# A change to a kernel

A Trainium2 kernel in raw Bass. Each change is traced through the code before it is run; then its result is given, and at the end why.

## The inputs

The reference program's inputs, by name, type and shape:

~~~text
x: float32 [4, 256, 256]
ctx_2048: float32 [4, 256, 256]
g_xattn: float32 [2]
g_ffn: float32 [2]
L0_xattn_w: float32 [256]
L0_xattn_u: float32 [256]
L0_ffn_w_gate: float32 [1024, 256]
L0_ffn_w_up: float32 [1024, 256]
L0_ffn_w_down: float32 [256, 1024]
L1_xattn_Wq: float32 [256, 256]
L1_xattn_Wk: float32 [256, 256]
L1_xattn_Wv: float32 [256, 256]
L1_ffn_gate_w: float32 [64, 256]
L1_ffn_gu_w: float32 [64, 128, 256]
L1_ffn_dp_w: float32 [64, 256, 64]
L1_ffn_sh_gate_w: float32 [64, 256]
L1_ffn_sh_up_w: float32 [64, 256]
L1_ffn_sh_down_w: float32 [256, 64]
L1_ffn_sh_gate1_w: float32 [1, 256]
~~~

## The kernel

This version passes the check below. Parts that the changes do not touch are left out, as marked.

~~~python
from contextlib import ExitStack
import numpy as np
import concourse.bass as bass
from concourse import mybir
F32 = mybir.dt.float32
F16 = mybir.dt.float16
BF16 = mybir.dt.bfloat16
ALU = mybir.AluOpType
ACT = mybir.ActivationFunctionType
AX = mybir.AxisListType
P = 128
B, S, D = 4, 256, 256
NT = B * S
TT = NT // P
HT = TT // 2
HALF = NT // 2
DK = D // P
INNER = 1024
KI = INNER // P
HEADS, HD = 32, 8
GROUPS = HEADS // 4
E, EI = 64, 64
PAIRS = E // 2 + 1
TOPK = 8
LN_EPS = 1e-5
Q_EPS = 1e-5
RMS_EPS = 1e-6
MAGIC = 12582912.0
NEG = -1e38
EXP_LN = "natural_log_exp_and_others"
ACT_SCALE = 16.0
W_SCALE = 64.0
UNSCALE = 1.0 / (ACT_SCALE * W_SCALE)
SEL_VALUE = 2.0 ** -6
DOWN_UNSCALE = 1.0 / (ACT_SCALE * W_SCALE * SEL_VALUE * W_SCALE)
def bass_flamingo(nc, x_in, ctxT_in, wkv_in, g_in, ffn_in, proj_in, gate_in, gu_in, dp_in,
                  identf_in, identh_in, sel_in, selS_in, out):
    with ExitStack() as stack:
        def sb(name, shape, dt=F32):
            return stack.enter_context(nc.sbuf_tensor(name, shape, dt))
        def sem(name):
            return stack.enter_context(nc.semaphore(name))
# ... lines 43 to 61 left out
        KT = sb("KT", [P, GROUPS, NT], F16)
# ... lines 63 to 79 left out
        def cut(region, start, words):
            return region[:, start:start + words]
        kT = cut(regA, 0, DK * NT).rearrange("p (h t) -> p h t", h=DK)
        fst = [cut(regA, 2048, 2048), cut(regA, 4096, 2048), cut(regB, 6144, 2048)]
        CH = 2 * S
# ... lines 85 to 89 left out
        QT = cut(regA, 0, 4096).bitcast(F16).rearrange("p (g t) -> p g t", g=GROUPS)
        sel = cut(regA, 4096, 2048).bitcast(F16)
        NE = 4
        Ex = cut(regA, 6144, NE * 1024).rearrange("p (b j n) -> p b j n", b=NE, j=2)
        NO = 3
# ... lines 95 to 100 left out
        LG = cut(regB, 0, 320).rearrange("p (t e) -> p t e", t=HT)
# ... lines 102 to 104 left out
        WHL = cut(regB, 1088, 256).bitcast(F16).rearrange("p (t e) -> p t e", t=HT)
        SHL = cut(regB, 1344, 4).bitcast(F16).rearrange("p (t e) -> p t e", t=HT)
        oat = cut(regB, 1536, 256)
        NW = 4
        PW = 2 * DK * P + D
# ... lines 110 to 112 left out
        WT = cut(regB, 8192, 512).bitcast(F16)
        ST = cut(regB, 8704, 512).bitcast(F16)
        YN = cut(regB, 0, 2048).rearrange("p (h t) -> p h t", h=DK)
# ... lines 116 to 142 left out
        ps = stack.enter_context(nc.psum_tensor("ps", [P, 8 * 512], F32))
        def bank(i, n=1):
            return ps[:, 512 * i:512 * (i + n)]
# ... lines 146 to 174 left out
        y_turned = sem("y_turned")
        x1_done = sem("x1_done")
        qs_ready = sem("qs_ready")
        xz_ready = sem("xz_ready")
# ... lines 179 to 191 left out
        sq_ready = sem("sq_ready")
        proj_read = sem("proj_read")
        sq_read = sem("sq_read")
        kn_ready = sem("kn_ready")
        repH = sem("repH")
        repL = sem("repL")
        rep_turned = sem("rep_turned")
        qk_ready = sem("qk_ready")
        hH_ready = sem("hH_ready")
        hL_ready = sem("hL_ready")
        score_done = sem("score_done")
        prob_ready = sem("prob_ready")
        pv_done = sem("pv_done")
        oT_ready = sem("oT_ready")
        o_turned = sem("o_turned")
        x3_done = sem("x3_done")
        logit_done = sem("logit_done")
        LG_ready = sem("LG_ready")
        ex_ready = sem("ex_ready")
        W_ready = sem("W_ready")
        W_turned = sem("W_turned")
        WT_ready = sem("WT_ready")
        mwH_ready = sem("mwH_ready")
        mwL_ready = sem("mwL_ready")
        egu_done = sem("egu_done")
        esilu_done = sem("esilu_done")
        et_done = sem("et_done")
        wb_done = sem("wb_done")
        inter_ready = sem("inter_ready")
        inH_ready = sem("inH_ready")
        inL_ready = sem("inL_ready")
        edown_done = sem("edown_done")
        acc_read = sem("acc_read")
        acc_turned = sem("acc_turned")
        out_ready = sem("out_ready")
        out_done = sem("out_done")
        x_rows = x_in.rearrange("(t p) d -> p t d", p=P)
        out_rows = out.rearrange("(t p) d -> p t d", p=P)
        CHUNKS = [(p, 0) for p in range(NW)] + [(p, 1) for p in range(NW)]
        CHUNKS += [(p, h) for p in range(NW, PAIRS - NW) for h in range(2)]
        CHUNKS += [(p, 0) for p in range(PAIRS - NW, PAIRS)] + [(p, 1) for p in range(PAIRS - NW, PAIRS)]
        NCH = len(CHUNKS)
        LAST_USE = [max(c for c in range(NCH) if CHUNKS[c][0] == p) for p in range(PAIRS)]
        FIRST_DONE = max(c for c in range(NCH) if CHUNKS[c][1] == 0)
        NORM_TILES = [(0, 4), (4, 8), (0, 4), (0, 4), (4, 8), (4, 6), (6, 8), (0, 4), (4, 8)]
        FORMER = {2: 0, 3: 2, 4: 1, 5: 4, 6: 4, 7: 3, 8: 6}
        FFN_NORMS = (2, 4)
        SPLIT_NORMS = (3, 5, 6, 7, 8)
        def normed_rows(q):
            return sum(b - a for i, (a, b) in enumerate(NORM_TILES[:q]) if i not in FFN_NORMS)
        def halves_before(q):
            return DK * SPLIT_NORMS.index(q)
        ROW_RUNS = [(0, 4), (4, 8), (8, 12), (12, 14), (14, 16)]
        BESIDE = {
            0: [("gate", 4)], 1: [("up", 4)], 2.5: [("turn_hidden", 4)], 3: [("down", 4)],
            3.5: [("gate", 5)], 4.5: [("up", 5)], 6: [("turn_hidden", 5)], 6.5: [("down", 5), ("stats", 5)],
            7: [("norm", 5)], 7.5: [("turn", 5)], 8.5: [("project", 12)], 9: [("project", 13), ("rows", 3)],
            9.5: [("gate", 6)], 10: [("split", 12)], 10.5: [("up", 6), ("split", 13)],
            12: [("turn_hidden", 6)], 12.5: [("down", 6), ("turn_rows", 12)], 13.5: [("turn_rows", 13)],
            14: [("gate", 7)], 15: [("up", 7)], 16.5: [("turn_hidden", 7)], 17: [("down", 7), ("stats", 6)],
            17.5: [("norm", 6)], 18: [("turn", 6)], 19: [("project", 14)], 19.5: [("project", 15)],
            20: [("rows", 4), ("heads_out", 0)], 20.5: [("split", 14), ("split", 15)],
            21: [("turn_rows", 14)], 21.5: [("turn_rows", 15)], 22: [("heads_out", 1)], 23: [("heads_out", 2)],
            24: [("heads_out", 3), ("stats", 7)], 25: [("norm", 7)], 25.5: [("turn", 7)], 26.5: [("logits", 0)],
            27: [("weigh", 0)], 28: [("turn_weights", 0)], 29: [("heads_out", 4)], 30: [("heads_out", 5)],
        }
        BESIDE_EXPERTS = {
            0: [("heads_out", 7), ("stats", 8)], 1: [("norm", 8)], 2: [("turn", 8)], 3: [("logits", 1)],
            4: [("weigh", 1), ("turn_weights", 1)],
        }
        NG = B * GROUPS
        block = stack.enter_context(nc.Block())
        @block.sync
        def _(sp):
            for i in range(2):
                sp.dma_start(x[:, HT * i:HT * (i + 1), :], x_rows[:, HT * i:HT * (i + 1), :]).then_inc(ld_x[i], 16)
                if i == 0:
                    sp.dma_start(identf[:, :], identf_in).then_inc(ld_const, 16)
                    sp.dma_start(wkv[:, :, :], wkv_in).then_inc(ld_const, 16)
                    sp.dma_start(gates[:, :], g_in).then_inc(ld_const, 16)
                    sp.dma_start(identh[:, :], identh_in).then_inc(ld_const, 16)
                    sp.dma_start(selS[:, :], selS_in).then_inc(ld_const, 16)
            for i in range(3):
                sp.dma_start(fst[i], ffn_in[:, i, :]).then_inc(ld_ffn[i], 16)
                if i == 1:
                    sp.dma_start(ctxT[:, :, :], ctxT_in).then_inc(ld_ctx, 16)
            sp.dma_start(proj[:, :, :], proj_in).then_inc(ld_proj, 16)
            sp.dma_start(gate[:, :, :], gate_in).then_inc(ld_proj, 16)
            sp.wait_ge(fw_ready, 3)
            sp.dma_start(sel[:, :], sel_in).then_inc(ld_sel, 16)
            sp.wait_ge(x2_done, TT)
            for p in range(PAIRS):
# ... lines 284 to 293 left out
        def _(pool):
            def clamp(m):
                pool.wait_ge(fz_ready, m + 1)
                nc.gpsimd.tensor_scalar(fst[m], fst[m], MAGIC + 1.0, MAGIC - 1.0,
                                        ALU.min, ALU.max).then_inc(fclamped, 1)
            def differences(c):
                h, s = c // 2, c % 2
                O = st["O"][:, s]
# ... lines 302 to 316 left out
        def _(act):
            done = [0]
            def post(ins):
                done[0] += 1
                ins.then_inc(a_ord, 1)
            def settle():
                act.wait_ge(a_ord, done[0])
            event = [0]
            def first_root(n):
                e = event[0]
                event[0] += 1
                act.wait_ge(var_ready, e + 1)
                post(nc.scalar.activation(lnv[:, 0:n], ve[:, e % 2, 0:n], ACT.Ln))
                settle()
                nc.scalar.activation(root[:, e % 2, 0:n], lnv[:, 0:n], ACT.Exp, scale=-0.5).then_inc(root_ready, 1)
                act.wait_ge(root_ready, e + 1)
            def abs_sum(m):
                act.wait_ge(ld_ffn[m], 16)
                nc.scalar.activation(cut(regB, 0, 2048), fst[m], ACT.Abs,
                                     accum_out=asum[:, m:m + 1]).then_inc(abs_done, 1)
                act.wait_ge(abs_done, m + 1)
            def to_integers(m):
                act.wait_ge(ws_ready, 1)
                nc.scalar.activation(fst[m], fst[m], ACT.Identity, bias=magic[:, 0:1],
                                     scale=rws[:, m:m + 1]).then_inc(fz_ready, 1)
            def drop_magic(m):
                act.wait_ge(fclamped, m + 1)
                nc.scalar.activation(fw[:, 2048 * m:2048 * (m + 1)], fst[m], ACT.Identity,
                                     bias=magic[:, 1:2]).then_inc(fw_ready, 1)
            def exponentials(c):
                s = c % 2
                for i, (n, b) in enumerate((("A2", wkv[:, 0, s:s + 1]), ("E2", 0.0), ("A", 0.0), ("E", wkv[:, 1, s:s + 1]))):
                    act.wait_ge(diff_done, 4 * c + i + 1)
                    nc.scalar.activation(wk[n][:, s, :], wk[n][:, s, :], ACT.Exp, bias=b).then_inc(exp_done, 1)
            def reciprocal_guess(c):
                s = c % 2
                act.wait_ge(den_ready, c + 1)
                post(nc.scalar.activation(wk["A"][:, s, :], wk["EV"][:, s, :], ACT.Ln))
                settle()
                nc.scalar.activation(wk["A"][:, s, :], wk["A"][:, s, :], ACT.Exp, scale=-1.0).then_inc(recip_ready, 1)
            def project(n, src):
                j = n % HT
                act.wait_ge(proj_done, n + 1)
                if n >= HT:
                    act.wait_ge(repL, n - HT + 1)
                post(nc.scalar.activation(kc[:, j, :], src[:, 0:D], ACT.Copy, scale=UNSCALE))
                if n >= 2:
                    act.wait_ge(sq_read, n - 1)
                nc.scalar.activation(sq[:, n % 2, :], src[:, 0:D], ACT.Square, scale=UNSCALE).then_inc(sq_ready, 1)
                if n < TT:
                    post(nc.scalar.activation(vaug[:, n, :, 0:HD],
                                              src[:, D:2 * D].rearrange("p (h d) -> p h d", h=HEADS),
                                              ACT.Copy, scale=UNSCALE))
                settle()
                act.wait_ge(sq_ready, n + 1)
                nc.scalar.nop().then_inc(proj_read, 1)
            def split(n):
                act.wait_ge(kn_ready, n + 1)
                if n >= 2:
                    act.wait_ge(rep_turned, n - 1)
                keys = n < TT
                dst = rep[:, n % 2, :, 0:4:2, :] if keys else rep[:, n % 2, :, 0:2, :]
                src = kc[:, n % HT, :].rearrange("p (h d) -> p h d", h=HEADS).unsqueeze(2).broadcast_to([P, HEADS, 2, HD])
                nc.scalar.copy(dst, src).then_inc(repH, 1)
            def high_halves(q, b0):
                a, b = NORM_TILES[q]
                act.wait_ge(xn_turned, q + 1)
                for k in range(DK):
                    nc.scalar.copy(hH[:, k, a * P:b * P], bank(b0 + k)[:, 0:(b - a) * P]).then_inc(hH_ready, 1)
            def tokens_to_integers(h):
                for j in range(HT):
                    t = h * HT + j
                    act.wait_ge(qs_ready, h + 1)
                    nc.scalar.activation(xn[:, t, :], xn[:, t, :], ACT.Identity,
                                         bias=magic[:, 0:1], scale=rqs[:, t:t + 1]).then_inc(xz_ready, 1)
            def turned_integers(h, b0):
                act.wait_ge(xn_turned, FFN_NORMS[h] + 1)
                for k in range(DK):
                    nc.scalar.activation(xq[:, k, h * HALF:(h + 1) * HALF], bank(b0 + k), ACT.Identity,
                                         bias=magic[:, 1:2]).then_inc(xq_ready, 1)
            def ffn_silu(t):
                act.wait_ge(gu_done, t + 1)
                if t >= 1:
                    act.wait_ge(hp_done, t)
                nc.scalar.activation(fsg, bank(2, 2), ACT.Silu, scale=sgs[:, t:t + 1]).then_inc(silu_done, 1)
            def ffn_turned(t):
                act.wait_ge(hz_turned, t + 1)
                if t >= 1:
                    act.wait_ge(down_done, t)
                nc.scalar.activation(hq[:, :, :], bank(6, 2).rearrange("p (k t) -> p k t", k=KI), ACT.Identity,
                                     bias=magic[:, 1:2]).then_inc(hq_ready, 1)
# ... lines 408 to 419 left out
            act.wait_ge(ld_ctx, 16)
            nc.scalar.activation(ctxH[:, :, :], ctxT[:, :, :], ACT.Copy, scale=ACT_SCALE).then_inc(splitH, 1)
            act.wait_ge(ld_proj, 32)
            nc.scalar.activation(projH[:, :, :], proj[:, :, :], ACT.Copy, scale=W_SCALE).then_inc(splitH, 1)
            nc.scalar.activation(gateH[:, :, :], gate[:, :, :], ACT.Copy, scale=W_SCALE).then_inc(splitH, 1)
            exponentials(0)
            exponentials(1)
            to_integers(0)
            to_integers(1)
            to_integers(2)
            for n in range(HT):
                project(n, bank(4 + n % 2))
            reciprocal_guess(0)
            reciprocal_guess(1)
            first_root(HT * HEADS)
            drop_magic(0)
            drop_magic(1)
            drop_magic(2)
            first_root(HT)
            for n in range(HT):
                split(n)
            for n in range(HT, TT):
                project(n, bank(4 + n % 2))
            tokens_to_integers(0)
            turned_integers(0, 2)
            first_root(HT * HEADS)
            exponentials(2)
            for n in range(HT, TT):
                split(n)
            exponentials(3)
            nc.scalar.preload_act_table(ACT.Silu)
            ffn_silu(0)
            ffn_silu(1)
            ffn_turned(0)
            ffn_silu(2)
            ffn_turned(1)
            nc.scalar.preload_act_table_set(EXP_LN)
            reciprocal_guess(2)
            reciprocal_guess(3)
            nc.scalar.preload_act_table(ACT.Silu)
            ffn_silu(3)
            ffn_turned(2)
            nc.scalar.preload_act_table_set(EXP_LN)
            ffn_turned(3)
            first_root(HT)
            first_root(HT)
            high_halves(3, 2)
            tokens_to_integers(1)
            project(TT, bank(4))
            project(TT + 1, bank(5))
            turned_integers(1, 6)
            project(TT + 2, bank(4))
            project(TT + 3, bank(5))
            first_root(HT * HEADS)
            for n in range(TT, TT + HT):
                split(n)
            def probabilities(u):
                act.wait_ge(score_done, u + 1)
                if u >= NE:
                    act.wait_ge(pv_done, (u - NE) // 2 + 1)
                nc.scalar.activation(Ex[:, u % NE, :, :], bank(2 * (u % 2), 2).rearrange("p (j n) -> p j n", j=2),
                                     ACT.Exp, scale=float(HD) ** -0.5).then_inc(prob_ready, 1)
            def beside(name, i, b0):
                if name == "project":
                    project(i, bank(6))
                elif name == "gate":
                    act.wait_ge(gate_done, i - HT + 1)
                    act.wait_ge(hp_done, i)
                    nc.scalar.preload_act_table(ACT.Silu)
                    nc.scalar.activation(fsg, bank(6, 2), ACT.Silu, scale=sgs[:, i:i + 1]).then_inc(silu_done, 1)
                    nc.scalar.preload_act_table_set(EXP_LN)
                elif name == "turn_hidden":
                    ffn_turned(i)
                elif name == "rows":
                    first_root((ROW_RUNS[i][1] - ROW_RUNS[i][0]) * HEADS)
                elif name == "split":
                    split(i)
                elif name == "norm":
                    first_root(NORM_TILES[i][1] - NORM_TILES[i][0])
                elif name == "turn":
                    high_halves(i, b0)
                elif name == "weigh":
                    act.wait_ge(LG_ready, i + 1)
                    for j in range(HT):
                        post(nc.scalar.activation(ex[:, j, :], LG[:, j, 0:E], ACT.Exp, bias=nmx[:, j:j + 1]))
                    nc.scalar.activation(ez[:, :], LG[:, :, E], ACT.Exp, scale=-1.0).then_inc(ex_ready, 1)
                elif name == "turn_weights":
                    act.wait_ge(W_turned, i + 1)
                    post(nc.scalar.copy(WT[:, i * HALF:(i + 1) * HALF], bank(b0).bitcast(F16)[:, 0:HALF]))
                    nc.scalar.copy(ST[0:2, i * HALF:(i + 1) * HALF],
                                   bank(b0 + 1)[0:2, :].bitcast(F16)[:, 0:HALF]).then_inc(WT_ready, 1)
            for n in range(NG):
                probabilities(2 * n)
                for name, i in BESIDE.get(n - 0.5, ()):
                    beside(name, i, 6)
                probabilities(2 * n + 1)
                for name, i in BESIDE.get(n, ()):
                    beside(name, i, 6)
            def weights_high(p):
                act.wait_ge(ld_pair[p % NW], 32 * (p // NW + 1))
                if p >= NW:
                    act.wait_ge(edown_done, LAST_USE[p - NW] + 1)
                nc.scalar.activation(mwH[:, p % NW, :], mst[:, p % NW, :], ACT.Copy, scale=W_SCALE).then_inc(mwH_ready, 1)
            def experts_high(d):
                if d >= 2:
                    act.wait_ge(edown_done, d - 1)
                act.wait_ge(inter_ready, d + 1)
                nc.scalar.copy(inH[:, d % 2, :], inter[:, d % 2, :]).then_inc(inH_ready, 1)
            for p in range(NW):
                weights_high(p)
            nc.scalar.preload_act_table(ACT.Silu)
            fetched = NW
            for c in range(NCH + 1):
                if c < NCH:
                    act.wait_ge(egu_done, c + 1)
                    if c >= 2:
                        act.wait_ge(inter_ready, c - 1)
                    nc.scalar.activation(sgm[:, c % 2, :], bank(4 + 2 * (c % 2)), ACT.Silu, scale=UNSCALE).then_inc(esilu_done, 1)
                if c >= 1:
                    experts_high(c - 1)
                for name, i in BESIDE_EXPERTS.get(c, ()):
                    if name in ("norm", "weigh"):
                        nc.scalar.preload_act_table_set(EXP_LN)
                    beside(name, i, 2)
                    if name in ("norm", "weigh"):
                        nc.scalar.preload_act_table(ACT.Silu)
                if c >= 2 and fetched < PAIRS and LAST_USE[fetched - NW] <= c - 2:
                    weights_high(fetched)
                    fetched += 1
                if c == FIRST_DONE + 2:
                    act.wait_ge(edown_done, FIRST_DONE + 1)
                    for k in range(DK):
                        nc.scalar.copy(accS[:, k, 0:HALF], bank(k)).then_inc(acc_read, 1)
            act.wait_ge(edown_done, NCH)
            for k in range(DK):
                nc.scalar.copy(accS[:, k, HALF:NT], bank(2 + k)).then_inc(acc_read, 1)
        @block.vector
        def _(dve):
            done = [0]
            def post(ins):
                done[0] += 1
                ins.then_inc(v_ord, 1)
            def settle():
                dve.wait_ge(v_ord, done[0])
            def link(ins):
                post(ins)
                settle()
            V = nc.vector
            begun, ended = [0], [0]
            def root_begin(src, n, mul, eps):
                e = begun[0]
                begun[0] += 1
                V.tensor_scalar(ve[:, e % 2, 0:n], src, mul, eps, ALU.mult, ALU.add).then_inc(var_ready, 1)
            def root_end(n, gain):
# ... lines 574 to 581 left out
                link(V.tensor_tensor(rstd[:, 0:n], newt[:, 0:n], r, ALU.mult))
            def stats(q):
                a, b = NORM_TILES[q]
                for t in range(a, b):
                    post(V.bn_stats(bn[:, t, :], x[:, t, :]))
                settle()
                for t in range(a, b):
                    post(V.bn_aggr(mv[:, t, :], bn[:, t, :]))
                settle()
                root_begin(mv[:, a:b, 1], b - a, 1.0, LN_EPS)
            def norm(q, gain):
                a, b = NORM_TILES[q]
                root_end(b - a, gain)
                if q in FORMER:
                    dve.wait_ge(xn_turned, FORMER[q] + 1)
                for t in range(a, b):
                    ins = V.tensor_scalar(xn[:, t, :], x[:, t, :], mv[:, t, 0:1], rstd[:, t - a:t - a + 1],
                                          ALU.subtract, ALU.mult)
                    if q in FFN_NORMS:
                        post(ins)
                    else:
                        ins.then_inc(xn_ready, 1)
            def chunk(c):
                h, s = c // 2, c % 2
                two = lambda a: a.rearrange("p (b n) -> p b n", b=2)
                return (h, s, two(kT[:, s, h * CH:(h + 1) * CH]), two(ctxT[:, s, h * CH:(h + 1) * CH]),
                        {n: two(wk[n][:, s, :]) for n in names}, {n: st[n][:, s] for n in st})
# ... lines 609 to 636 left out
            def quotient(c):
                h, s, k, v, W, Z = chunk(c)
                dve.wait_ge(recip_ready, c + 1)
                dve.wait_ge(den_ready, c + 1)
                post(V.tensor_tensor(W["EV"], W["EV"], W["A"], ALU.mult))
                post(V.tensor_tensor(W["NO"], W["NO"], W["A"], ALU.mult))
                settle()
                V.scalar_tensor_tensor(YN[:, s, h * CH:(h + 1) * CH], wk["EV"][:, s, :], -2.0, wk["NO"][:, s, :],
                                       ALU.add, ALU.mult).then_inc(y_ready, 1)
            def weight_scales():
                dve.wait_ge(abs_summed, 1)
                link(V.tensor_scalar(ws[:, 0:3], bank(7)[:, 0:3], 1.0 / (INNER * D), Q_EPS, ALU.mult, ALU.add))
                post(V.tensor_scalar(wdt[:, :], ws[:, 2:3], tg[:, 1:2], None, ALU.mult))
                V.reciprocal(rws[:, 0:3], ws[:, 0:3]).then_inc(ws_ready, 1)
            def project(n):
                j = n % HT
                dve.wait_ge(sq_ready, n + 1)
                V.tensor_reduce(ss[:, j * HEADS:(j + 1) * HEADS], sq[:, n % 2, :].rearrange("p (h d) -> p h d", h=HEADS),
                                AX.X, ALU.add).then_inc(sq_read, 1)
            def rows_begin(r):
                a, b = ROW_RUNS[r]
                dve.wait_ge(sq_read, b)
                root_begin(ss[:, (a % HT) * HEADS:(a % HT + b - a) * HEADS], (b - a) * HEADS, 1.0 / HD, RMS_EPS)
            def rows_end(r):
                a, b = ROW_RUNS[r]
                root_end((b - a) * HEADS, 1.0)
                dve.wait_ge(proj_read, b)
                for n in range(a, b):
                    rows = kc[:, n % HT, :].rearrange("p (h d) -> p h d", h=HEADS)
                    root = rstd[:, (n - a) * HEADS:(n - a + 1) * HEADS]
                    V.tensor_tensor(rows, rows, root.unsqueeze(2).broadcast_to([P, HEADS, HD]),
                                    ALU.mult).then_inc(kn_ready, 1)
                dve.wait_ge(kn_ready, b)
            def split(n):
                keys = n < TT
                dve.wait_ge(repH, n + 1)
                R = rep[:, n % 2]
                rows = kc[:, n % HT, :].rearrange("p (h d) -> p h d", h=HEADS).unsqueeze(2).broadcast_to([P, HEADS, 2, HD])
                hi, lo = (R[:, :, 0:4:2, :], R[:, :, 1:4:2, :]) if keys else (R[:, :, 0:2, :], R[:, :, 2:4, :])
                V.tensor_tensor(lo, rows, hi, ALU.subtract).then_inc(repL, 1)
            def turn_rows(n, src):
                dve.wait_ge(rep_turned, n + 1)
                dst = KT if n < TT else QT
                t = n % TT
                V.tensor_copy(dst[:, :, t * P:(t + 1) * P],
                              src.bitcast(F16).rearrange("p (g t) -> p g t", g=GROUPS)).then_inc(qk_ready, 1)
            def low_halves(q, b0):
                a, b = NORM_TILES[q]
                for k in range(DK):
                    dve.wait_ge(hH_ready, halves_before(q) + k + 1)
                    V.tensor_tensor(hL[:, k, a * P:b * P], bank(b0 + k)[:, 0:(b - a) * P], hH[:, k, a * P:b * P],
                                    ALU.subtract).then_inc(hL_ready, 1)
            def add_y(h):
                for j in range(HT):
                    t = h * HT + j
                    dve.wait_ge(y_turned, (t | 1) + 1)
                    V.scalar_tensor_tensor(x[:, t, :], bank(j // 2)[:, (j % 2) * D:(j % 2 + 1) * D], ntg[:, 0:1],
                                           x[:, t, :], ALU.mult, ALU.add).then_inc(x1_done, 1)
                dve.wait_ge(x1_done, HT * (h + 1))
            def token_scales(h):
                settle()
                hs = slice(h * HT, (h + 1) * HT)
                link(V.tensor_reduce(amax[:, hs], xn[:, hs, :], AX.X, ALU.max, apply_absolute_value=True))
                link(V.tensor_scalar(qs[:, hs], amax[:, hs], 1.0 / 127.0, Q_EPS, ALU.mult, ALU.add))
                post(V.tensor_scalar(sus[:, hs], qs[:, hs], ws[:, 1:2], None, ALU.mult))
                post(V.tensor_scalar(sgs[:, hs], qs[:, hs], ws[:, 0:1], None, ALU.mult))
                V.reciprocal(rqs[:, hs], qs[:, hs]).then_inc(qs_ready, 1)
                settle()
            def ffn_inner(t, up):
                dve.wait_ge(silu_done, t + 1)
                dve.wait_ge(gu_done, t + 1)
                V.tensor_tensor(fhp, up, fsg, ALU.mult).then_inc(hp_done, 1)
                dve.wait_ge(hp_done, t + 1)
                link(V.tensor_reduce(tiny[:, 0:1], fhp, AX.X, ALU.max, apply_absolute_value=True))
                link(V.tensor_scalar(tiny[:, 1:2], tiny[:, 0:1], sus[:, t:t + 1], 1.0 / 127.0, ALU.mult, ALU.mult))
                link(V.tensor_scalar(tiny[:, 2:3], tiny[:, 1:2], Q_EPS, None, ALU.add))
                link(V.reciprocal(tiny[:, 3:4], tiny[:, 2:3]))
                link(V.tensor_tensor(tiny[:, 4:5], tiny[:, 3:4], sus[:, t:t + 1], ALU.mult))
                post(V.tensor_tensor(so[:, t:t + 1], tiny[:, 2:3], wdt[:, :], ALU.mult))
                if t >= 1:
                    dve.wait_ge(hz_turned, t)
                V.tensor_scalar(fz, fhp, tiny[:, 4:5], MAGIC, ALU.mult, ALU.add).then_inc(hz_ready, 1)
                settle()
                dve.wait_ge(hz_ready, t + 1)
            def ffn_residual(t, down):
                dve.wait_ge(down_done, t + 1)
                V.scalar_tensor_tensor(x[:, t, :], down, so[:, t:t + 1], x[:, t, :],
                                       ALU.mult, ALU.add).then_inc(x2_done, 1)
# ... lines 725 to 733 left out
            dve.wait_ge(ld_x[0], 16)
            stats(0)
            dve.wait_ge(ld_x[1], 16)
            stats(1)
            norm(0, 1.0)
            norm(1, 1.0)
            dve.wait_ge(tanh_done, 1)
            post(V.tensor_scalar(ntg[:, :], tg[:, :], -1.0, None, ALU.mult))
# ... lines 742 to 746 left out
            dve.wait_ge(ld_ctx, 16)
            for i, (lo, hi, src, scale) in enumerate(((ctxL, ctxH, ctxT, ACT_SCALE), (projL, projH, proj, W_SCALE),
                                                      (gateL, gateH, gate, W_SCALE))):
                dve.wait_ge(splitH, i + 1)
                V.scalar_tensor_tensor(lo[:, :, :], src[:, :, :], scale, hi[:, :, :], ALU.mult,
                                       ALU.subtract).then_inc(splitL, 1)
            sums(0)
            sums(1)
            for n in range(HT):
                project(n)
            rows_begin(0)
            quotient(0)
            quotient(1)
            rows_end(0)
            add_y(0)
            stats(2)
            for n in range(HT):
                split(n)
                if n >= 1:
                    turn_rows(n - 1, bank(6 + (n - 1) % 2))
            turn_rows(HT - 1, bank(6 + (HT - 1) % 2))
            norm(2, 1.0)
            token_scales(0)
            running_max(2)
            running_max(3)
            for n in range(HT, TT):
                project(n)
            rows_begin(1)
            rows_end(1)
            for n in range(HT, TT):
                split(n)
                if n >= HT + 1:
                    turn_rows(n - 1, bank(6 + (n - 1) % 2))
            turn_rows(TT - 1, bank(6 + (TT - 1) % 2))
            up, down = bank(4, 2), [bank(t % 2)[:, 0:D] for t in range(HT)]
            ffn_inner(0, up)
            sums(2)
            ffn_residual(0, down[0])
            ffn_inner(1, up)
            sums(3)
            ffn_residual(1, down[1])
            ffn_inner(2, up)
            quotient(2)
            quotient(3)
            ffn_residual(2, down[2])
            ffn_inner(3, up)
            add_y(1)
            ffn_residual(3, down[3])
            dve.wait_ge(x2_done, HT)
            stats(3)
            stats(4)
            norm(3, ACT_SCALE)
            norm(4, 1.0)
            token_scales(1)
            low_halves(3, 2)
            for n in range(TT, TT + HT):
                project(n)
            rows_begin(2)
            rows_end(2)
            for n in range(TT, TT + HT):
                split(n)
                turn_rows(n, bank(n % 2))
            def heads_out(t, b0):
                dve.wait_ge(o_turned, t + 1)
                o = bank(b0, 2).rearrange("p (h e) -> p h e", e=32)
                link(V.reciprocal(rden[:, :].unsqueeze(2), o[:, :, HD:HD + 1]))
                link(V.tensor_tensor(oat.rearrange("p (h d) -> p h d", h=HEADS), o[:, :, 0:HD],
                                     rden[:, :].unsqueeze(2).broadcast_to([P, HEADS, HD]), ALU.mult))
                V.scalar_tensor_tensor(x[:, t, :], oat, tg[:, 2:3], x[:, t, :], ALU.mult, ALU.add).then_inc(x3_done, 1)
                dve.wait_ge(x3_done, t + 1)
            def logits(h, src):
                dve.wait_ge(logit_done, h + 1)
                link(V.tensor_scalar(LG[:, :, 0:E + 1], src.rearrange("p (t e) -> p t e", t=HT)[:, :, 0:E + 1], UNSCALE,
                                     None, ALU.mult))
                for j in range(HT):
                    post(V.max(mx[:, j, :], LG[:, j, 0:E]))
                settle()
                V.tensor_scalar(nmx[:, :], mx[:, :, 0], -1.0, None, ALU.mult).then_inc(LG_ready, 1)
                for j in range(HT):
                    post(V.match_replace(zap[:, j, :], mx[:, j, :], LG[:, j, 0:E], 2.0 * NEG))
                settle()
            def weigh(h):
                dve.wait_ge(ex_ready, h + 1)
                for j in range(HT):
                    post(V.scalar_tensor_tensor(Wf[:, j, :], zap[:, j, :], NEG, ex[:, j, :], ALU.is_lt, ALU.mult,
                                                accum_out=esum[:, j:j + 1]))
                link(V.tensor_scalar(ez[:, :], ez[:, :], 1.0, None, ALU.add))
                post(V.reciprocal(esum[:, :], esum[:, :]))
                link(V.reciprocal(sgt[:, :], ez[:, :]))
                link(V.tensor_tensor(Wf[:, :, :], Wf[:, :, :], esum[:, :].unsqueeze(2).broadcast_to([P, HT, E]), ALU.mult))
                if h >= 1:
                    dve.wait_ge(W_turned, h)
                post(V.tensor_copy(WHL[:, :, 0:E], Wf[:, :, :]))
                link(V.tensor_copy(SHL[:, :, 0:1], sgt[:, :].unsqueeze(2)))
                post(V.tensor_tensor(WHL[:, :, E:2 * E], Wf[:, :, :], WHL[:, :, 0:E], ALU.subtract))
                V.tensor_tensor(SHL[:, :, 1:2], sgt[:, :].unsqueeze(2), SHL[:, :, 0:1], ALU.subtract).then_inc(W_ready, 1)
            def beside(name, i, b0):
                if name == "project":
                    project(i)
                elif name == "up":
                    ffn_inner(i, bank(6, 2))
                elif name == "down":
                    ffn_residual(i, bank(6)[:, 0:D])
                    dve.wait_ge(x2_done, i + 1)
                elif name == "rows":
                    rows_begin(i)
                    rows_end(i)
                elif name == "split":
                    split(i)
                elif name == "turn_rows":
                    turn_rows(i, bank(7))
                elif name == "stats":
                    stats(i)
                elif name == "norm":
                    norm(i, ACT_SCALE)
                elif name == "turn":
                    low_halves(i, b0)
                elif name == "heads_out":
                    heads_out(i, b0)
                elif name == "logits":
                    logits(i, bank(b0))
                elif name == "weigh":
                    weigh(i)
            def heads_sum(n):
                b, g = n // GROUPS, n % GROUPS
                dve.wait_ge(pv_done, n + 1)
                if b >= NO:
                    dve.wait_ge(o_turned, 2 * (b - NO + 1))
                V.tensor_copy(oT[:, b % NO, g, :], bank(4 + n % 2)[:, 0:S]).then_inc(oT_ready, 1)
            for n in range(NG + 1):
                for name, i in BESIDE.get(n - 0.5, ()):
                    beside(name, i, 6)
                if n >= 1:
                    heads_sum(n - 1)
                for name, i in BESIDE.get(n, ()):
                    beside(name, i, 6)
            def weights_low(p):
                dve.wait_ge(mwH_ready, p + 1)
                V.scalar_tensor_tensor(mwL[:, p % NW, :], mst[:, p % NW, :], W_SCALE, mwH[:, p % NW, :],
                                       ALU.mult, ALU.subtract).then_inc(mwL_ready, 1)
            for p in range(NW):
                weights_low(p)
                if p == 0:
                    heads_out(6, 2)
            fetched = NW
            for c in range(NCH + 1):
                d = c - 1
                if c >= 1:
                    dve.wait_ge(wb_done, d + 1)
                    dve.wait_ge(et_done, d + 1)
                    if d >= 2:
                        dve.wait_ge(inH_ready, d - 1)
                    V.tensor_tensor(inter[:, d % 2, :], bank(4 + 2 * (d % 2)), sgm[:, d % 2, :], ALU.mult).then_inc(inter_ready, 1)
                if c < NCH:
                    dve.wait_ge(esilu_done, c + 1)
                    V.tensor_tensor(sgm[:, c % 2, :], bank(5 + 2 * (c % 2)), sgm[:, c % 2, :], ALU.mult).then_inc(et_done, 1)
                if c >= 1:
                    dve.wait_ge(inH_ready, d + 1)
                    if d >= 2:
                        dve.wait_ge(edown_done, d - 1)
                    V.tensor_tensor(inL[:, d % 2, :], inter[:, d % 2, :], inH[:, d % 2, :], ALU.subtract).then_inc(inL_ready, 1)
                for name, i in BESIDE_EXPERTS.get(c, ()):
                    beside(name, i, 2)
                if c >= 2 and fetched < PAIRS and LAST_USE[fetched - NW] <= c - 2:
                    weights_low(fetched)
                    fetched += 1
            for t in range(TT):
                dve.wait_ge(acc_turned, t + 1)
                V.scalar_tensor_tensor(x[:, t, :], bank(4 + t % 4)[:, 0:D], tgd[:, 0:1], x[:, t, :],
                                       ALU.mult, ALU.add).then_inc(out_ready, 1)
        @block.tensor
        def _(pe):
            T = nc.tensor
            def turn_norm(q, b0):
                a, b = NORM_TILES[q]
                for t in range(a, b):
                    if q in FFN_NORMS:
                        pe.wait_ge(xz_ready, t + 1)
                    else:
                        pe.wait_ge(xn_ready, normed_rows(q) + t - a + 1)
                    for k in range(DK):
                        mm = T.transpose(bank(b0 + k)[:, (t - a) * P:(t - a + 1) * P], xn[:, t, k * P:(k + 1) * P], identf[:, :])
                mm.then_inc(xn_turned, 1)
            def three_pass(out_ap, wH, wL, aH, aL):
                n = 0
                for k in range(DK):
                    for w, a in ((wH, aH), (wH, aL), (wL, aH)):
                        mm = T.matmul(out_ap, w(k), a(k), start=(n == 0), stop=(n == 3 * DK - 1))
                        n += 1
                return mm
            def project(n, dst):
                keys = n < TT
                t = n % TT
                H, L = (ctxH, ctxL) if keys else (hH, hL)
                if keys:
                    pe.wait_ge(splitL, 3)
                else:
                    q = 3 if t < HT else 5 + (t - HT) // 2
                    pe.wait_ge(hL_ready, halves_before(q) + DK)
                cols = slice(D, 3 * D) if keys else slice(0, D)
                width = 2 * D if keys else D
                three_pass(dst[:, 0:width],
                           lambda k: H[:, k, t * P:(t + 1) * P], lambda k: L[:, k, t * P:(t + 1) * P],
                           lambda k: projH[:, k, cols], lambda k: projL[:, k, cols]).then_inc(proj_done, 1)
            def turn_rows(n, dst):
                pe.wait_ge(repL, n + 1)
                for g in range(GROUPS):
                    mm = T.transpose(dst.bitcast(F16)[:, g * P:(g + 1) * P],
                                     rep[:, n % 2, 4 * g:4 * g + 4, :, :], identh[:, :])
                mm.then_inc(rep_turned, 1)
            def turn_y(h):
                pe.wait_ge(y_ready, 2 * (h + 1))
                for j in range(HT):
                    for k in range(DK):
                        t = h * HT + j
                        mm = T.transpose(bank(j // 2)[:, (j % 2) * D + k * P:(j % 2) * D + (k + 1) * P],
                                         YN[:, k, t * P:(t + 1) * P], identf[:, :])
                    mm.then_inc(y_turned, 1)
            def widen(t, w, b0):
                for n in range(2):
                    for k in range(DK):
                        mm = T.matmul(bank(b0 + n), xq[:, k, t * P:(t + 1) * P],
                                      w[:, k, n * 512:(n + 1) * 512], start=(k == 0), stop=(k == DK - 1))
                return mm
            def gate_up(t):
                if t >= 1:
                    pe.wait_ge(silu_done, t)
                    pe.wait_ge(hp_done, t)
                widen(t, fwg, 2)
                widen(t, fwu, 4).then_inc(gu_done, 1)
            def turn_hidden(t):
                pe.wait_ge(hz_ready, t + 1)
                for k in range(KI):
                    mm = T.transpose(bank(6 + k // 4)[:, (k % 4) * P:(k % 4 + 1) * P], fz[:, k * P:(k + 1) * P], identf[:, :])
                mm.then_inc(hz_turned, 1)
            def narrow(t, dst):
                pe.wait_ge(hq_ready, t + 1)
                for k in range(KI):
                    mm = T.matmul(dst, hq[:, k, :], fwd[:, k, :], start=(k == 0), stop=(k == KI - 1))
                mm.then_inc(down_done, 1)
            pe.wait_ge(ld_const, 80)
            turn_norm(0, 0)
            turn_norm(1, 2)
            pe.wait_ge(const_set, 1)
            pe.wait_ge(abs_done, 3)
            T.matmul(bank(7)[:, 0:3], ones[:, :], asum[:, 0:3], start=True, stop=True).then_inc(abs_summed, 1)
            for n in range(HT):
                if n >= 2:
                    pe.wait_ge(proj_read, n - 1)
                project(n, bank(4 + n % 2))
            pe.wait_ge(kT_ready, 4)
            turn_y(0)
            pe.wait_ge(proj_read, HT - 1)
            project(HT, bank(4))
            pe.wait_ge(proj_read, HT)
            project(HT + 1, bank(5))
            pe.wait_ge(ws_ready, 1)
            for n in range(HT):
                if n >= 2:
                    pe.wait_ge(qk_ready, n - 1)
                turn_rows(n, bank(6 + n % 2))
            for n in range(HT + 2, TT):
                pe.wait_ge(proj_read, n - 1)
                project(n, bank(4 + n % 2))
            turn_norm(2, 2)
            pe.wait_ge(xq_ready, 2)
            pe.wait_ge(fw_ready, 3)
            pe.wait_ge(proj_read, TT)
            pe.wait_ge(x1_done, HT)
            gate_up(0)
            for n in range(HT, TT):
                pe.wait_ge(qk_ready, n - 1)
                turn_rows(n, bank(6 + n % 2))
            pe.wait_ge(qk_ready, TT)
            for t in range(HT):
                if t + 1 < HT:
                    gate_up(t + 1)
                if t >= 1:
                    pe.wait_ge(hq_ready, t)
                turn_hidden(t)
                if t >= 2:
                    pe.wait_ge(x2_done, t - 1)
                narrow(t, bank(t % 2)[:, 0:D])
                if t == HT - 1 - 1:
                    pe.wait_ge(x2_done, HT - 1)
                    turn_y(1)
                    pe.wait_ge(x1_done, 2 * HT)
            pe.wait_ge(silu_done, HT)
            turn_norm(3, 2)
            pe.wait_ge(hp_done, HT)
            project(TT, bank(4))
            project(TT + 1, bank(5))
            pe.wait_ge(hq_ready, HT)
            turn_norm(4, 6)
            for n in range(TT + 2, TT + HT):
                pe.wait_ge(proj_read, n - 1)
                project(n, bank(4 + n % 2))
            pe.wait_ge(x2_done, HT)
            for n in range(TT, TT + HT):
                if n >= TT + 2:
                    pe.wait_ge(qk_ready, n - 1)
                turn_rows(n, bank(n % 2))
            reader = {6: (xq_ready, 4), 7: (xq_ready, 4), 2: (prob_ready, 2 * NG), 3: (prob_ready, 2 * NG)}
            def take(b, sem_value):
                pe.wait_ge(*reader[b])
                reader[b] = sem_value
            def beside(name, i, b0):
                if name == "project":
                    take(6, (proj_read, i + 1))
                    project(i, bank(6))
                elif name == "turn_rows":
                    take(7, (qk_ready, i + 1))
                    turn_rows(i, bank(7))
                elif name == "gate":
                    for b in (6, 7):
                        take(b, (silu_done, i + 1))
                    widen(i, fwg, 6).then_inc(gate_done, 1)
                elif name == "up":
                    for b in (6, 7):
                        take(b, (hp_done, i + 1))
                    widen(i, fwu, 6).then_inc(gu_done, 1)
                elif name == "turn_hidden":
                    for b in (6, 7):
                        take(b, (hq_ready, i + 1))
                    turn_hidden(i)
                elif name == "down":
                    take(6, (x2_done, i + 1))
                    narrow(i, bank(6)[:, 0:D])
                elif name == "turn":
                    for b in (b0, b0 + 1):
                        take(b, (hL_ready, halves_before(i) + DK))
                    turn_norm(i, b0)
                elif name == "heads_out":
                    for b in (b0, b0 + 1):
                        take(b, (x3_done, i + 1))
                    pe.wait_ge(oT_ready, GROUPS * (i // 2 + 1))
                    for g in range(GROUPS):
                        mm = T.transpose(bank(b0 + g // 4)[:, (g % 4) * P:(g % 4 + 1) * P],
                                         oT[:, (i // 2) % NO, g, (i % 2) * P:(i % 2 + 1) * P], identf[:, :])
                    mm.then_inc(o_turned, 1)
                elif name == "logits":
                    take(b0, (LG_ready, i + 1))
                    pe.wait_ge(hL_ready, halves_before(7 + i) + DK)
                    for j in range(HT):
                        t = i * HT + j
                        n = 0
                        for k in range(DK):
                            for a in (hH, hL):
                                for w in (gateH, gateL):
                                    mm = T.matmul(bank(b0)[:, j * P:j * P + E + 1], a[:, k, t * P:(t + 1) * P], w[:, k, :],
                                                  start=(n == 0), stop=(n == 4 * DK - 1))
                                    n += 1
                    mm.then_inc(logit_done, 1)
                elif name == "turn_weights":
                    take(b0, (WT_ready, i + 1))
                    take(b0 + 1, (WT_ready, i + 1))
                    pe.wait_ge(W_ready, i + 1)
                    for j in range(HT):
                        T.transpose(bank(b0).bitcast(F16)[:, j * P:(j + 1) * P], WHL[:, j, :], identh[:, :])
                    for j in range(HT):
                        mm = T.transpose(bank(b0 + 1)[0:2, :].bitcast(F16)[:, j * P:(j + 1) * P], SHL[:, j, :], identh[:, :])
                    mm.then_inc(W_turned, 1)
# ... lines 1109 to 1119 left out
            def weighted_values(n):
# ... lines 1121 to 1130 left out
                mm.then_inc(pv_done, 1)
            for n in range(NG + 1):
                if n % GROUPS == 0 and n < NG:
                    pe.wait_ge(qk_ready, TT + 2 * (n // GROUPS + 1) if n >= NG // 2 else TT + HT)
                if n < NG:
                    scores(2 * n)
                    scores(2 * n + 1)
                for name, i in BESIDE.get(n - 0.5, ()):
                    beside(name, i, 6)
                if n >= 1:
                    weighted_values(n - 1)
                for name, i in BESIDE.get(n, ()):
                    beside(name, i, 6)
            def experts_in(c):
                p, h = CHUNKS[c]
# ... lines 1146 to 1158 left out
            def routing_weights(c):
                p, h = CHUNKS[c]
                pe.wait_ge(esilu_done, c + 1)
                if h == 1:
                    pe.wait_ge(WT_ready, 2)
                if p < PAIRS - 1:
                    mm = T.matmul(bank(4 + 2 * (c % 2)), sel[:, p * P:(p + 1) * P], WT[:, h * HALF:(h + 1) * HALF], start=True, stop=True)
                else:
                    mm = T.matmul(bank(4 + 2 * (c % 2)), selS[:, :], ST[0:2, h * HALF:(h + 1) * HALF], start=True, stop=True)
                mm.then_inc(wb_done, 1)
# ... lines 1169 to 1179 left out
            pe.wait_ge(WT_ready, 1)
            pe.wait_ge(oT_ready, NG)
            beside("heads_out", 6, 2)
            for c in range(NCH + 2):
                if c < NCH:
# ... lines 1185 to 1187 left out
                if c >= 2:
                    experts_out(c - 2)
                for name, i in BESIDE_EXPERTS.get(c, ()):
                    beside(name, i, 2)
            for t in range(TT):
                pe.wait_ge(acc_read, DK * (t // HT + 1))
# ... lines 1194 to 1199 left out
def kernel(x, ctx_2048, g_xattn, g_ffn, L0_xattn_w, L0_xattn_u, L0_ffn_w_gate, L0_ffn_w_up, L0_ffn_w_down,
# ... lines 1201 to 1204 left out
    A = np.asarray
    def rows(a):
        a = A(a)
        return a.reshape(-1, P, a.shape[-1]).transpose(1, 0, 2)
# ... lines 1209 to 1243 left out
    args = [nc.dram_tensor(n, a.shape, mybir.dt.from_np(a.dtype), kind="ExternalInput").ap() for n, a in arrays.items()]
    args.append(nc.dram_tensor("out_0_dram", (NT, D), F32, kind="ExternalOutput").ap())
# ... lines 1246 to 1249 left out
~~~

## The check

Each version is built for the chip and then run in the instruction-level simulator with its race detector on. The run must end, and the outputs must be finite and agree with the reference within bounds. A version can fail by a data race, a semaphore race, a deadlock, NaN or inf, wrong values, a read of memory that it has not written, or a refusal by the build. The simulator fills memory that was never written with NaN and refuses most reads of bytes that still belong to an earlier tile.

## Change 1, to the kernel above

~~~diff
--- before.py
+++ after.py
@@ -233,10 +233,10 @@
         NCH = len(CHUNKS)
         LAST_USE = [max(c for c in range(NCH) if CHUNKS[c][0] == p) for p in range(PAIRS)]
         FIRST_DONE = max(c for c in range(NCH) if CHUNKS[c][1] == 0)
-        NORM_TILES = [(0, 4), (4, 8), (0, 4), (0, 4), (4, 8), (4, 6), (6, 8), (0, 4), (4, 8)]
-        FORMER = {2: 0, 3: 2, 4: 1, 5: 4, 6: 4, 7: 3, 8: 6}
-        FFN_NORMS = (2, 4)
-        SPLIT_NORMS = (3, 5, 6, 7, 8)
+        NORM_TILES = [(0, 4), (4, 8), (0, 4), (4, 8), (0, 4), (4, 6), (6, 8), (0, 4), (4, 8)]
+        FORMER = {2: 0, 3: 1, 4: 2, 5: 3, 6: 3, 7: 4, 8: 6}
+        FFN_NORMS = (2, 3)
+        SPLIT_NORMS = (4, 5, 6, 7, 8)
         def normed_rows(q):
             return sum(b - a for i, (a, b) in enumerate(NORM_TILES[:q]) if i not in FFN_NORMS)
         def halves_before(q):
@@ -463,7 +463,7 @@
             ffn_turned(3)
             first_root(HT)
             first_root(HT)
-            high_halves(3, 2)
+            high_halves(4, 2)
             tokens_to_integers(1)
             project(TT, bank(4))
             project(TT + 1, bank(5))
@@ -510,9 +510,12 @@
                                    bank(b0 + 1)[0:2, :].bitcast(F16)[:, 0:HALF]).then_inc(WT_ready, 1)
             for n in range(NG):
                 probabilities(2 * n)
+                for name, i in BESIDE.get(n - 1, ()):
+                    beside(name, i, 6)
+                probabilities(2 * n + 1)
                 for name, i in BESIDE.get(n - 0.5, ()):
                     beside(name, i, 6)
-                probabilities(2 * n + 1)
+            for n in (NG - 1, NG - 0.5):
                 for name, i in BESIDE.get(n, ()):
                     beside(name, i, 6)
             def weights_high(p):
@@ -791,21 +794,23 @@
             ffn_residual(2, down[2])
             ffn_inner(3, up)
             add_y(1)
+            stats(3)
             ffn_residual(3, down[3])
             dve.wait_ge(x2_done, HT)
-            stats(3)
             stats(4)
-            norm(3, ACT_SCALE)
-            norm(4, 1.0)
+            norm(3, 1.0)
+            norm(4, ACT_SCALE)
             token_scales(1)
-            low_halves(3, 2)
+            low_halves(4, 2)
             for n in range(TT, TT + HT):
                 project(n)
             rows_begin(2)
             rows_end(2)
             for n in range(TT, TT + HT):
                 split(n)
-                turn_rows(n, bank(n % 2))
+                if n >= TT + 1:
+                    turn_rows(n - 1, bank((n - 1) % 2))
+            turn_rows(TT + HT - 1, bank(1))
             def heads_out(t, b0):
                 dve.wait_ge(o_turned, t + 1)
                 o = bank(b0, 2).rearrange("p (h e) -> p h e", e=32)
@@ -874,12 +879,11 @@
                     dve.wait_ge(o_turned, 2 * (b - NO + 1))
                 V.tensor_copy(oT[:, b % NO, g, :], bank(4 + n % 2)[:, 0:S]).then_inc(oT_ready, 1)
             for n in range(NG + 1):
-                for name, i in BESIDE.get(n - 0.5, ()):
-                    beside(name, i, 6)
                 if n >= 1:
                     heads_sum(n - 1)
-                for name, i in BESIDE.get(n, ()):
-                    beside(name, i, 6)
+                for m in (n - 0.5, n):
+                    for name, i in BESIDE.get(m, ()):
+                        beside(name, i, 6)
             def weights_low(p):
                 dve.wait_ge(mwH_ready, p + 1)
                 V.scalar_tensor_tensor(mwL[:, p % NW, :], mst[:, p % NW, :], W_SCALE, mwH[:, p % NW, :],
@@ -941,7 +945,7 @@
                 if keys:
                     pe.wait_ge(splitL, 3)
                 else:
-                    q = 3 if t < HT else 5 + (t - HT) // 2
+                    q = 4 if t < HT else 5 + (t - HT) // 2
                     pe.wait_ge(hL_ready, halves_before(q) + DK)
                 cols = slice(D, 3 * D) if keys else slice(0, D)
                 width = 2 * D if keys else D
@@ -1026,18 +1030,19 @@
                 turn_hidden(t)
                 if t >= 2:
                     pe.wait_ge(x2_done, t - 1)
+                if t == HT - 1:
+                    pe.wait_ge(x1_done, 2 * HT)
                 narrow(t, bank(t % 2)[:, 0:D])
                 if t == HT - 1 - 1:
                     pe.wait_ge(x2_done, HT - 1)
                     turn_y(1)
-                    pe.wait_ge(x1_done, 2 * HT)
             pe.wait_ge(silu_done, HT)
-            turn_norm(3, 2)
+            turn_norm(4, 2)
             pe.wait_ge(hp_done, HT)
             project(TT, bank(4))
             project(TT + 1, bank(5))
             pe.wait_ge(hq_ready, HT)
-            turn_norm(4, 6)
+            turn_norm(3, 6)
             for n in range(TT + 2, TT + HT):
                 pe.wait_ge(proj_read, n - 1)
                 project(n, bank(4 + n % 2))
~~~

### Trace

1. The hunks in order.
 - Tables: norms 3 and 4 swap tile ranges and kinds. `NORM_TILES[3]=(4,8)`, `NORM_TILES[4]=(0,4)`, `FFN_NORMS=(2,3)`, and `FORMER` and `SPLIT_NORMS` follow. These feed waits on xn_turned, xn_ready, hH_ready and hL_ready.
 - ACT: `high_halves(3, 2)` becomes `high_halves(4, 2)` (banks 2, 3, buffer hH).
 - ACT: the BESIDE lists move later among the probabilities.
 - DVE: stats(3) goes before `ffn_residual(3, ...)`, norms 3 and 4 swap gains, low_halves(4, 2) is used, and turn_rows lags split by one (banks 0, 1).
 - DVE: heads_sum goes before the BESIDE lists.
 - PE: project takes q = 4 for t < HT.
 - PE: the x1_done wait moves to t = 3, before narrow; turn_norm(4, 2) comes first and turn_norm(3, 6) later.

2. Sizes: NT = 1024, TT = 8, HT = 4, DK = 2, GROUPS = 8, NG = 32. `normed_rows(4)` counts norms 0 and 1 only, which is 8. `halves_before(4)` is 0, and `halves_before(5)` is 2. These match one early split norm of two halves, as before.

3. DVE stats(3): do tiles 4..7 of x hold their final values? `add_y(1)` ends with `dve.wait_ge(x1_done, HT * (h + 1))`, which is 8. The bn_stats reads follow it, and `ffn_residual(3, down[3])` writes only tile 3. stats(4) reads tiles 0..3 after `dve.wait_ge(x2_done, HT)`. The root events are still begun in the order 3, 4, each with n = 4, matching ACT's two `first_root(HT)` calls. This closes.

4. DVE norm(3, 1.0) waits xn_turned >= FORMER[3]+1 = 2, the end of turn_norm(1), the last reader of xn tiles 4..7. norm(4, ACT_SCALE) waits for 3, the end of turn_norm(2), the last reader of tiles 0..3. Both counts are met early in PE's stream. norm(4) then raises xn_ready from 8 to 12. token_scales(1) has `settle()` first, and norm(3) was posted because 3 is in FFN_NORMS. It reads xn tiles 4..7 and raises qs_ready to 2. No fault here.

5. PE's x1_done wait. At t = 2: narrow(2, bank 0), then x2_done >= 3, then turn_y(1) into banks 0 and 1. At t = 3: turn_hidden(3) into banks 6, 7, then `pe.wait_ge(x1_done, 2 * HT)`, then narrow(3) into bank 1. DVE's add_y(1) needs y_turned and comes after ffn_inner(3), whose hz_ready feeds turn_hidden(3). Since add_y does not need narrow(3), no cycle forms, and bank 1 has been read before it is overwritten.

6. Now xn_turned. Each turn_norm call ends in one `mm.then_inc(xn_turned, 1)`. PE's order is turn_norm(0), (1), (2), then the changed `turn_norm(4, 2)`, and only later `turn_norm(3, 6)`. The values afterwards are:
 - after q = 0: 1
 - after q = 1: 2
 - after q = 2: 3
 - after q = 4: 4
 - after q = 3: 5

 The index q + 1 no longer equals the count for 3 and 4. Before the change PE's order was 3 then 4, so they agreed.

7. Who waits by index? `high_halves(q, b0)` has `act.wait_ge(xn_turned, q + 1)`. The changed `high_halves(4, 2)` waits for 5. `turned_integers(1, 6)` waits `FFN_NORMS[h] + 1` = 4. Is the 5 reachable before ACT gets past high_halves? The fifth increment is the last transpose of turn_norm(3, 6).

8. PE between the fourth and fifth increments: `pe.wait_ge(hp_done, HT)`, then `project(TT, bank(4))`. There keys is False and t = 0, so q = 4 and the wait is `hL_ready >= halves_before(4) + DK` = 2. hL_ready starts at 0: its only printed increments are in low_halves, and the first call is `low_halves(4, 2)`. That waits `hH_ready >= 1`. hH_ready is raised only in high_halves, after its xn_turned wait, and the first call is ACT's `high_halves(4, 2)`.

9. The cycle is therefore: ACT waits for xn_turned 5; PE would give it in turn_norm(3, 6) but sits before it at project(8) waiting for hL_ready 2; DVE sits at low_halves waiting for hH_ready 1; ACT would give that after its wait. Each engine's waits are in its own instruction stream, so nothing later can overtake.

10. Could some other increment of xn_turned supply the fifth? Later turn_norm calls are in PE's `beside`, behind project(8). ACT and DVE never increment it in the printed lines. Even if project were passed, turn_norm(3, 6) waits `xz_ready >= 5`, which comes from `tokens_to_integers(1)`, placed after high_halves on ACT. That is a second cycle through the same wait.

11. Does anything stop the engines before that point? ACT's `first_root(HT)` twice is fed by stats(3) and stats(4). PE's turn_norm(4, 2) waits silu_done 4 and xn_ready 9..12, both given. So all three engines arrive at the cycle.

12. The other places, briefly. The lagged turn_rows: split(8), split(9) with turn_rows(8, bank 0), up to turn_rows(11, bank 1). PE writes bank n % 2 and waits qk_ready n - 1 from n = 10, so banks and counts agree. In ACT's new BESIDE walk, trip n runs keys n - 1 and n - 0.5, and the tail runs 31 and 31.5, so every key is visited once in the old order. For key 2.5 (turn_hidden 4), ACT acts after probabilities(7), and PE issues scores(6) and scores(7) before its own beside on trip 3, so no cycle shows. scores and weighted_values are partly left out, so their own waits stay unexamined. These places come after the stall anyway.

13. Weighing. No race shows in the printed lines up to the stall. The cycle of steps 6 to 10 does not depend on timing: the wait for 5 stands ahead of everything that lets PE make the fifth increment. Differences, root_end, sums and experts code are partly left out but do not bear on it. The forecast is a deadlock, with ACT in `high_halves(4, 2)`, DVE in `low_halves(4, 2)` and PE in `project(TT, bank(4))`.

Verdict before the run: it deadlocks (chance of passing: 2 in 100).

### Result

The version deadlocked.

~~~text
DeadlockException: Deadlock detected!
simulate(): machine quiescent with 42 timeline(s) still parked — deadlock:
  core 0 I-1828: parked on SemWait { wait: SyncWait { sync_type: semaphore, id: 160, ant_name: Some("hH_ready"), wait_mode: sem_ge_imm, wait_value: Some(1), wait_reg: None }, receive_overhead_ns: 7 }
  core 0 I-3327: parked on SemWait { wait: SyncWait { sync_type: semaphore, id: 161, ant_name: Some("hL_ready"), wait_mode: sem_ge_imm, wait_value: Some(2), wait_reg: None }, receive_overhead_ns: 29 }
[cut]
~~~

## Trying a fix

Steps 6 to 10 of the trace found this: DVE's `hH_ready` wait for 1 is in `low_halves(4, 2)`, and PE's `hL_ready` wait for 2 is in `project(TT, bank(4))`. The message is cut before any ACT line. A repair must make turn order match norm number; issuing norm 3 first on PE and ACT leaves every index-based wait correct.

~~~diff
--- before.py
+++ after.py
@@ -464,6 +464,6 @@
             first_root(HT)
             first_root(HT)
+            tokens_to_integers(1)
             high_halves(4, 2)
-            tokens_to_integers(1)
             project(TT, bank(4))
             project(TT + 1, bank(5))
@@ -1038,10 +1038,10 @@
                     turn_y(1)
             pe.wait_ge(silu_done, HT)
+            pe.wait_ge(hq_ready, HT)
+            turn_norm(3, 6)
             turn_norm(4, 2)
             pe.wait_ge(hp_done, HT)
             project(TT, bank(4))
             project(TT + 1, bank(5))
-            pe.wait_ge(hq_ready, HT)
-            turn_norm(3, 6)
             for n in range(TT + 2, TT + HT):
                 pe.wait_ge(proj_read, n - 1)
~~~

DVE raises `qs_ready` to 2 before `low_halves`, so ACT can finish the integers, PE turns norm 3 as count 4 and norm 4 as count 5, and `high_halves(4, 2)` proceeds. Banks 6 and 7 stay guarded by `hq_ready`, banks 2 and 3 by `silu_done`. `FORMER` and `turned_integers` then count correctly. The remaining risk is a second fault in the shifted BESIDE walk or in left-out waits of `scores` and `weighted_values`; the printed dependencies show no cycle there. Chance of passing: 86 in 100.

The patched version passed the check.

The run confirms that the cycle is gone and that no second fault shows in the simulator (the patched version was not run on a chip). The patch cures the fault: all of the change's tables and moved lists stay. It orders more than the fault needs, since `project(TT, bank(4))` and `project(TT + 1, bank(5))` now stand behind `tokens_to_integers(1)` and `turn_norm(3, 6)`. No hunk was tested alone. The try said that a repair must make the turn order match the norm number; that is too strict. The counts can be mended instead, with PE and ACT left in the change's order: `high_halves(4, 2)` would wait for 4 and `turned_integers(1, 6)` for 5, and `FORMER[5]` and `FORMER[6]` would be 4, because the fifth increment then marks the end of `turn_norm(3, 6)`.

## Why change 1 failed

The rule comes from the code: a counting semaphore that is waited on by index needs its increments issued in index order, or its readers' counts taken from the issue order, because each `turn_norm` call adds one to `xn_turned` whatever its `q`. Before the change PE issued norms 3 and 4 in that order, so `q + 1` was the true count. The waits form a true cycle, so a chip would hang too (not run).

The trace in hindsight. The trace's forecast was right, and by the real cause. Steps 6 to 9 decided it, and they hold. Step 12 left the waits inside `scores` and `weighted_values` open. The patched version keeps the later order of the BESIDE lists, the lagged `turn_rows` and the moved `x1_done` wait, so its pass clears those doubts under the simulator. Step 10 named a further cycle through `xz_ready`. It shaped the repair: moving the PE calls alone would have left PE waiting for integers that ACT makes only after `high_halves(4, 2)`, so `tokens_to_integers(1)` had to move ahead as well.

To carry over. When phases that share one counting semaphore are renumbered or reordered, list the producer's calls in issue order and compare the running count with each reader's index-based wait. Then check what the producer itself waits for before the increment that the reader needs.
